# A change to a kernel

A Trainium2 kernel in Tile. Each change is traced through the code before it is run; then its result is given, and at the end why.

## The inputs

The reference program's inputs, by name, type and shape:

~~~text
x: float32 [4, 256, 56, 56]
L0_conv_w1: float32 [32, 256]
L0_conv_b1: float32 [32]
L0_conv_w2: float32 [32, 256]
L0_conv_b2: float32 [32]
L0_conv_w3: float32 [256, 256]
L0_conv_b3: float32 [256]
L0_conv_wp: float32 [2, 2]
L0_conv_bp: float32 [2]
L0_conv_bn1_g: float32 [34]
L0_conv_bn1_b: float32 [34]
L0_conv_bn1_m: float32 [34]
L0_conv_bn1_v: float32 [34]
L0_conv_cw1: float32 [32, 34]
L0_conv_bn2_g: float32 [32]
L0_conv_bn2_b: float32 [32]
L0_conv_bn2_m: float32 [32]
L0_conv_bn2_v: float32 [32]
L0_conv_cw2: float32 [32, 32]
L0_conv_cb2: float32 [32]
L1_attn_qkv_w: float32 [768, 256]
L1_attn_qkv_b: float32 [768]
L1_attn_proj_w: float32 [256, 256]
L1_attn_proj_b: float32 [256]
L1_ffn_attention_mask: float32 [8, 1, 1, 4096]
L1_ffn_wr: float32 [256, 1]
L1_ffn_br: float32 [1]
L1_ffn_w1: float32 [256, 1024]
L1_ffn_b1: float32 [1024]
L1_ffn_w2: float32 [1024, 256]
L1_ffn_b2: float32 [256]
~~~

## The kernel

This version passes the check below. Parts that the changes do not touch are left out, as marked.

~~~python
from contextlib import ExitStack
import concourse.bass as bass
import concourse.tile as tile
from concourse import mybir
from concourse._compat import with_exitstack
F32 = mybir.dt.float32
I32 = mybir.dt.int32
AF = mybir.ActivationFunctionType
ALU = mybir.AluOpType
AX = mybir.AxisListType
PSUM = bass.MemoryType.PSUM
DRAM = bass.MemoryType.DRAM
P = 128
NB = 4
C = 256
H = W = 56
HW = H * W
KS = 7
PAD = 3
KK = KS * KS
WP = W + 2 * PAD
REL = 32
SH = 8
BN_EPS = GN_EPS = 1e-5
LN_EPS = 1e-5
NH = 8
DH = 32
# ... lines 28 to 30 left out
TOPK = int(0.5 * HW) - 1
CH = 8 * W
NCH = HW // CH
NT = (HW + P - 1) // P
TB = 112
NTB = HW // TB
ROW_N = C + 4
SHIFTS = (28, 24, 20, 16, 12, 8, 4, 0)
COLS = (
# ... lines 40 to 48 left out
def bn_affine(nc, pool, par, n, eps, tag):
    s = pool.tile([n, 1], F32, tag=f"{tag}s", name=f"{tag}s")
    nc.scalar.activation(s, par[:, 3:4], AF.Sqrt, bias=eps)
    nc.vector.reciprocal(s, s)
    nc.vector.tensor_tensor(s, s, par[:, 0:1], ALU.mult)
    t = pool.tile([n, 1], F32, tag=f"{tag}t", name=f"{tag}t")
    nc.vector.tensor_tensor(t, s, par[:, 2:3], ALU.mult)
    nc.vector.tensor_tensor(t, par[:, 1:2], t, ALU.subtract)
    return s, t
ROW, COLUMN = 0, 1
SLOTS = (
    [(ki, 0, COLUMN, 4) for ki in range(KS)]
    + [(0, kj, ROW, 4) for kj in range(4, KS)]
# ... lines 62 to 93 stand in the diff
    dram = ctx.enter_context(tc.tile_pool(name="conv_dram", bufs=1, space=DRAM))
    x3d = dram.tile([NB, REL, NPL, PLANE], F32, name="x3d")
    a1d = dram.tile([NB, REL, HW], F32, name="a1d")
# ... lines 97 to 104 stand in the diff
    nc.scalar.dma_start(gavg, d["gavg"])
    w12 = const.tile([P, 2, 2 * REL], F32, name="w12")
    nc.scalar.dma_start(w12, d["w12T"].rearrange("(c p) o -> p c o", p=P))
    w3 = const.tile([P, 2, C], F32, name="w3")
    nc.scalar.dma_start(w3, d["w3T"].rearrange("(c p) o -> p c o", p=P))
    cw1 = const.tile([P, P], F32, name="cw1")
    nc.scalar.dma_start(cw1, d["cw1_diag"])
    cw1p = const.tile([8, P], F32, name="cw1p")
    nc.scalar.dma_start(cw1p, d["cw1_pos"])
    cw2 = const.tile([P, P], F32, name="cw2")
    nc.scalar.dma_start(cw2, d["cw2_diag"])
    turn = const.tile([P, 2, P], F32, name="turn")
    nc.scalar.dma_start(turn, d["turn"])
    same = const.tile([P, P], F32, name="same")
    nc.scalar.dma_start(same, d["same"])
    eps = const.tile([P, 1], F32, name="eps")
    nc.vector.memset(eps, GN_EPS)
# ... lines 122 to 127 stand in the diff
        sh12[REL : 2 * REL], s1[REL : 2 * REL], col("b2")[REL : 2 * REL], None, ALU.mult
    )
    mm = ctx.enter_context(tc.tile_pool(name="mm", bufs=3, space=PSUM))
# ... lines 131 to 145 stand in the diff
        mv = sp.tile([P, 2, 2], F32, tag="mv", name=f"mv{n}")
        ts = held.pop(("xa", n))
        for q in range(NCH):
            for c in range(2):
                ve.bn_stats(st[:, c, q], ts[q][:, c])
# ... lines 151 to 156 stand in the diff
        te.matmul(pm[:, 0:2], gavg, mv[:, :, 0], start=True, stop=True)
        yield
        gm = sp.tile([P, 2], F32, tag="gm", name=f"gm{n}")
        ve.tensor_copy(gm, pm[:, 0:2])
        dv = sp.tile([P, 2], F32, tag="dv", name=f"dv{n}")
        ve.tensor_tensor(dv, mv[:, :, 0], gm, ALU.subtract)
        ve.tensor_tensor(dv, dv, dv, ALU.mult)
        ve.tensor_tensor(dv, dv, mv[:, :, 1], ALU.add)
        pv = mm.tile([P, 512], F32, tag="mm", name=f"pv{n}")
        te.matmul(pv[:, 0:2], gavg, dv, start=True, stop=True)
        rs = sp.tile([P, 2], F32, tag="rs", name=f"rs{n}")
        se.activation(rs, pv[:, 0:2], AF.Sqrt, bias=eps)
        yield
        ve.reciprocal(rs, rs)
        sh = sp.tile([P, 2], F32, tag="sh", name=f"sh{n}")
        ve.scalar_tensor_tensor(sh, gm, -1.0, rs, ALU.mult, ALU.mult)
        held["norm", n] = sh, rs
# ... lines 174 to 196 stand in the diff
        less = pp.tile([8 * NS, 3 * FB4], F32, name="less")
# ... lines 198 to 206 stand in the diff
                at = b * FB4 + i * (W - PAD)
                src = bordersd[:, :, at : at + 1]
                nc.scalar.dma_start(
                    edge[:, b, :, :, i],
                    bass.AP(
                        src.tensor, src.offset,
# ... lines 213 to 245 stand in the diff
        f = slice(q * CH, (q + 1) * CH)
        at = f"{n}_{q}"
        t = held.pop(("xb", n, q))
        for c in range(2):
# ... lines 250 to 265 stand in the diff
        yield
        for g in range(2):
            pt = mm.tile([P, 512], F32, tag="mm", name=f"p3_{at}_{g}")
            for c in range(2):
                te.matmul(
                    pt[:, :CH], w3[:, c, g * P : (g + 1) * P], t[:, c],
                    start=c == 0, stop=c == 1,
# ... lines 273 to 343 stand in the diff
        return view(y[:pn], t * FB4 + PAD, [[W, (e - t) * RB], [1, INNER]])
# ... lines 345 to 357 stand in the diff
                a1[:pn].unsqueeze(1).to_broadcast([pn, m, RB, W]),
                bass.AP(
                    first.tensor, first.offset,
                    [list(first.ap[0]), [step, m], [WP, RB], [1, W]],
                ),
                ALU.subtract,
            )
        def bend(i):
            a, z = GROUPS[i]
            se.activation(y1[: size(a), a:z], y1[: size(a), a:z], AF.Relu)
        def hidden(t, e):
            p1 = p1s[t] = mm.tile([P, 512], F32, tag="mm", name=f"p1_{k}_{t}")
            n = (e - t) * RB * INNER
            te.matmul(
                p1[:, :n], cw1[: size(t)], inner(y1, t, e, size(t)),
                start=True, stop=border is None, skip_group_check=True,
            )
            if border is not None:
                te.matmul(
                    p1[:, :n], cw1p, inner(held.pop(("pos", k, t)), 0, e - t, 8),
                    start=False, stop=True, skip_group_check=True,
                )
# ... lines 380 to 388 stand in the diff
            t, e = HALVES[i]
            n = RB * 2 * PAD
            pn = size(t)
            be = p1s["placed", i] = yp.tile(
                [P, HALVES[0][1] * n], F32, tag="be", name=f"be_{k}_{i}", bufs=2
            )
            ve.scalar_tensor_tensor(
                be[:pn, : (e - t) * n], p1s.pop(("borders", i))[:pn, : (e - t) * n], s2[:pn],
                near[:pn, 1 if border is None else border, t * n : e * n],
                ALU.mult, ALU.add,
            )
        def bend_borders(i):
            t, e = HALVES[i]
            pn = size(t)
            n = RB * 2 * PAD
            se.activation(
                outer(y2, t, e, pn),
                p1s.pop(("placed", i))[:pn, : (e - t) * n].rearrange(
                    "p (r i w) -> p r i w", i=2, w=PAD
                ),
                AF.Relu,
# ... lines 410 to 417 stand in the diff
        def bend_more(t, e):
            p1 = p1s.pop(t)
            n = RB * INNER
            for a in range(t, e):
                pn = size(a)
                se.activation(
                    inner(y2, a, a + 1, pn),
                    p1[:pn, (a - t) * n : (a - t + 1) * n].rearrange("p (h w) -> p h w", w=INNER),
                    AF.Relu, bias=tb[:pn, a : a + 1], scale=s2[:pn],
                )
        def logits(t, e):
            p2 = p2s[t] = mm.tile([P, 2, 256], F32, tag="mm", name=f"p2_{k}_{t}")
# ... lines 430 to 433 left out
        def keep(t, e):
# ... lines 435 to 447 left out
        for i, pair in enumerate(pairs):
            yield "load_pos", 2 * i, load_pos, pair
            yield "hidden", 2 * i, hidden, pair
            yield "bend_more", 2 * i, bend_more, pair
            yield "logits", 2 * i, logits, pair
            yield "keep", 2 * i, keep, pair
    def softmax(k):
        lg = held["lg", k]
        z = zp.tile([P, 2, 256], F32, tag="z", name=f"z_{k}")
        mx = smp.tile([P, FB4], F32, tag="mx", name=f"mx_{k}")
        other = smp.tile([P, FB4], F32, tag="other", name=f"other_{k}", bufs=1)
        def begin():
            se.activation(z[:, :, :FB4], lg[:, 0:2], AF.Identity)
        def largest(*parts):
            for t, i, n in parts:
                m = z[: size(t), i : i + n, :FB4]
                ve.tensor_tensor(m, lg[: size(t), t : t + n], m, ALU.max)
        def split():
            se.activation(other, z[:, 1, :FB4], AF.Identity)
        def join():
            ve.tensor_tensor(mx, other, z[:, 0, :FB4], ALU.max)
        def turned(i):
            te.matmul(z[:, 1, :FB4], turn[:, i], mx, start=True, stop=True)
        def over_turned(i):
            ve.tensor_tensor(z[:, 1, :FB4] if i else mx, mx, z[:, 1, :FB4], ALU.max)
        def lower(a, e):
            pn = size(a)
            ve.tensor_tensor(
                lg[:pn, a:e], lg[:pn, a:e],
                z[:pn, 1:2, :FB4].to_broadcast([pn, e - a, FB4]), ALU.subtract,
            )
        def exponents(a, e):
            se.activation(lg[: size(a), a:e], lg[: size(a), a:e], AF.Exp)
        def add_up(a, e):
            if a == 0:
                held["zz", k] = zp.tile([P, 2, 256], F32, tag="zz", name=f"zz_{k}")
            for t in range(a, e):
                j = t % 4
                te.matmul(
                    held["zz", k][j * REL : (j + 1) * REL, 0, :FB4], same[: size(t), :REL],
                    lg[: size(t), t], start=t < 4, stop=t + 4 >= NS, skip_group_check=True,
                )
        def gather():
            zs = held["zs", k] = smp.tile([P, FB4], F32, tag="zs", name=f"zs_{k}")
            se.activation(zs, held["zz", k][:, 0, :FB4], AF.Identity)
        def spread():
            te.matmul(
                held["zz", k][:, 1, :FB4], same, held.pop(("zs", k)), start=True, stop=True
            )
        def invert():
            rz = held["rz", k] = smp.tile([P, FB4], F32, tag="rz", name=f"rz_{k}")
            ve.reciprocal(rz, held.pop(("zz", k))[:, 1, :FB4])
        yield "begin", 0, begin, ()
        yield "largest_0", 0, largest, ((2, 0, 2), (4, 0, 2), (6, 0, 2))
        yield "largest_1", 0, largest, ((8, 0, 2), (10, 0, 2), (12, 1, 1))
        yield "split", 0, split, ()
        yield "join", 0, join, ()
        for i in range(2):
            yield f"turned_{i}", 0, turned, (i,)
            yield f"over_{i}", 0, over_turned, (i,)
        for i, part in enumerate(((0, 5), (5, 10), (10, 13))):
            yield f"lower_{i}", 0, lower, part
            yield f"exp_{i}", 0, exponents, part
        yield "add_up_0", 0, add_up, (0, 4)
        yield "add_up_1", 0, add_up, (4, NS)
        yield "gather", 0, gather, ()
        yield "spread", 0, spread, ()
# ... lines 515 to 521 stand in the diff
            e = exp[t] = exps.tile([P, FB4], F32, tag="exp", name=f"exp_{k}_{t}")
# ... lines 523 to 534 stand in the diff
        def add(t):
            done.append(t)
            if len(done) == 1:
                held["acc", k] = accp.tile([P, 512], F32, tag="acc", name=f"acc_{k}")
            acc = held["acc", k]
            pr = made.pop(t)
            for j in range(4):
                te.matmul(
                    acc[j * REL : (j + 1) * REL, : 2 * FB4], same[: size(t), :REL],
                    pr[: size(t), 2 * j : 2 * j + 2], start=len(done) == 1,
                    stop=len(done) == NS, skip_group_check=True,
                )
        def divide():
            o = smp.tile([P, 2, FB4], F32, tag="o", name=f"o_{k}")
            ve.tensor_tensor(
                o, held.pop(("acc", k))[:, : 2 * FB4].rearrange("p (s f) -> p s f", s=2),
                held.pop(("rz", k)).unsqueeze(1).to_broadcast([P, 2, FB4]), ALU.mult,
            )
            held["o", k] = o
        def more():
            nc.gpsimd.tensor_tensor(xr, xr, held.pop(("o", k)), ALU.add)
        def store():
# ... lines 557 to 582 stand in the diff
            step, rank = AT[name]
            parts.setdefault(k * ROUND + step + late, []).append((rank, do, of))
# ... lines 585 to 595 stand in the diff
            if r - 1 in plan:
                n, q = plan[r - 1]
                if q < 0:
                    held["xa", n] = [load(n, q) for q in range(3)]
                else:
                    held["xb", n, q] = load(n, q)
        for make, first in ((relation, "differ"), (softmax, "begin"), (values, "weights")):
            k, off = divmod(step - AT[first][0], ROUND)
            if off == 0 and 0 <= k < nk:
                enter(k, make)
        for _, do, of in sorted(parts.pop(step, []), key=lambda p: p[0]):
            do(*of)
        side = [s for s in side if next(s, held) is not held]
    assert not parts and not side
class InOrder:
    def __init__(self, tc, engine):
        self.tc, self.engine = tc, engine
    def __getattr__(self, name):
        of = getattr(self.engine, name)
        return lambda *a, **k: self.tc.keep_in_program_order(of(*a, **k))
NP = DH * (DH - 1) // 2
NF = 512
# ... lines 618 to 624 stand in the diff
    tp = ctx.enter_context(tc.tile_pool(name="t", bufs=2))
    lnp = ctx.enter_context(tc.tile_pool(name="attn_ln", bufs=2))
    outp = ctx.enter_context(tc.tile_pool(name="attn_out", bufs=2))
    tkp = ctx.enter_context(tc.tile_pool(name="tokens", bufs=2))
    slp = ctx.enter_context(tc.tile_pool(name="select", bufs=1))
    mm = ctx.enter_context(tc.tile_pool(name="attn_mm", bufs=2, space=PSUM))
    accp = ctx.enter_context(tc.tile_pool(name="attn_acc", bufs=2, space=PSUM))
    sm = ctx.enter_context(tc.tile_pool(name="attn_sm", bufs=2, space=PSUM))
    inner = ctx.enter_context(ExitStack())
    xnp = inner.enter_context(tc.tile_pool(name="xn", bufs=2))
# ... lines 635 to 637 left out
    stp = inner.enter_context(tc.tile_pool(name="sums", bufs=1))
    qp = inner.enter_context(tc.tile_pool(name="q", bufs=2))
    ve, te, se, sy = (
        InOrder(tc, e) for e in (nc.vector, nc.tensor, nc.scalar, nc.sync)
    )
    par = const.tile([P, len(COLS)], F32, name="apar")
# ... lines 644 to 653 left out
    pairs = const.tile([P, NF], F32, name="pairs")
# ... lines 655 to 659 left out
    own = const.tile([P, 4, DH], F32, name="own")
# ... lines 661 to 665 left out
    mean_w = const.tile([P, P], F32, name="amean")
    nc.vector.memset(mean_w, 1.0 / C)
    eps = const.tile([P, 1], F32, name="aeps")
# ... lines 669 to 673 left out
    before = const.tile([TB, TB], F32, name="before")
# ... lines 675 to 688 left out
    xns, held, later = {}, {}, []
    def load(b, q, tag):
        t = tp.tile([P, 2, CH], F32, tag=tag, name=f"{tag}{b}_{q}")
        sy.dma_start(
            t, xs[b, :, q * CH : (q + 1) * CH].rearrange("(c p) f -> p c f", p=P)
        )
        return t
    def normalise(b, q):
        t = load(b, q, "t")
        yield
        p = sm.tile([P, 512], F32, tag="sm", name=f"mean_{b}_{q}")
        for c in range(2):
            te.matmul(p[:, :CH], mean_w, t[:, c], start=c == 0, stop=c == 1)
        xc = xns[b][:, :, q * CH : (q + 1) * CH]
        ve.tensor_tensor(xc, t, p[:, :CH].unsqueeze(1).to_broadcast([P, 2, CH]), ALU.subtract)
        sq = lnp.tile([P, 2, CH], F32, tag="sq", name=f"sq_{b}_{q}", bufs=1)
        se.activation(sq, xc, AF.Square)
        yield
        n = CH // 4
        p = sm.tile([P, 512], F32, tag="sm", name=f"var_{b}_{q}")
        for c in range(2):
            for j, r in enumerate(QUARTERS):
                te.matmul(
                    p[r, :n], mean_w[:, :DH], sq[:, c, j * n : (j + 1) * n],
                    start=c == 0, stop=c == 1, skip_group_check=True,
                )
        var = lnp.tile([P, n], F32, tag="var", name=f"var_{b}_{q}")
        ve.tensor_copy(var, p[:, :n])
        yield
        rs = lnp.tile([P, CH], F32, tag="rs", name=f"rs_{b}_{q}")
        r = lnp.tile([P, 4], F32, tag="dev", name=f"dev_{b}_{q}")
        sy.dma_start(
            r[:112],
            bass.AP(var.tensor, var.offset, [[var.ap[0][0] * DH, 4], [4, 28], [1, 4]]),
        )
        yield
        yield
        se.activation(r[:112], r[:112], AF.Sqrt, bias=eps[:112])
        yield
        ve.reciprocal(r[:112], r[:112])
        flat = dram.tile([1, CH], F32, tag="flat4", name=f"flat_{b}_{q}")
        sy.dma_start(flat.rearrange("r (a w) -> (r a) w", w=4), r[:112])
        sy.dma_start(rs, flat.to_broadcast([P, CH]))
        yield
        yield
        ve.tensor_tensor(xc, xc, rs.unsqueeze(1).to_broadcast([P, 2, CH]), ALU.mult)
    def keys(b, g):
        xn = xns[b]
        accs = accp.tile([P, 512], F32, tag="acc", name=f"accs_{b}_{g}")
        accq = accp.tile([P, 512], F32, tag="acc", name=f"accq_{b}_{g}")
        held["sums", b, g] = accs, accq
        vs, kts = {}, {}
        size = lambda m: min(P, HW - m * P)
# ... lines 742 to 763 left out
        def features(m):
            mn = size(m)
            kT = kts.pop(m)
            p = [
                mm.tile([P, 2, 512], F32, tag="mm", name=f"pf{i}_{b}_{g}_{m}") for i in range(2)
# ... lines 769 to 778 left out
        def add(m, phi):
            mn = size(m)
            v, ls = vs.pop(m), lss[m % NKV]
            first, last = m == 0, m == NT - 1
# ... lines 783 to 801 left out
        waiting = None
        for m in range(NT):
            phi = features(m)
            if waiting:
                add(*waiting)
# ... lines 807 to 812 left out
        add(*waiting)
    def coefficients(b, g):
        at = f"{b}_{g}"
# ... lines 816 to 822 left out
        line = cp.tile([P, 1], F32, tag="line", name=f"line_{at}")
# ... lines 824 to 875 left out
        gram, line = held["form", b, g]
# ... lines 877 to 895 left out
    def queries(b):
        def add(q, g, k, phi):
            cf, cd = held["coef", b, g]
            if k == 0:
                held["acc"] = accp.tile([P, 512], F32, tag="acc", name=f"acc_{b}_{q}_{g}")
            acc = held["acc"]
# ... lines 902 to 916 left out
        waiting = None
        for q in range(NCH):
            for g in range(2):
# ... lines 920 to 924 left out
                for k in range(FB):
                    qT = held["q", b, q][0]
                    p = [
                        mm.tile([P, 2, 512], F32, tag="mm", name=f"pg{k}{i}_{b}_{q}_{g}")
# ... lines 929 to 936 left out
                    for i in range(2):
                        se.activation(
                            phi[:, 2 * i : 2 * i + 2, :CH], p[i][:, :, :CH], AF.Square,
                            bias=unit[:, int(k == FB - 1) : int(k == FB - 1) + 1],
                        )
                    if waiting:
                        add(*waiting)
                    waiting = q, g, k, phi
                    yield
        add(*waiting)
    def divide(b, q, g, av):
# ... lines 948 to 968 left out
        for h, to in enumerate(QUARTERS):
# ... lines 970 to 977 left out
    def tokens_out(b, q, both):
        t = load(b, q, "tr")
        if q == 0:
            held["rows", b] = slp.tile([TB, NTB, ROW_N], F32, tag="rows", name=f"rows_{b}")
            held["w", b] = slp.tile([TB, NTB], F32, tag="w", name=f"w_{b}", bufs=2)
        rows = held["rows", b][:, q * 4 : q * 4 + 4]
# ... lines 984 to 1006 left out
        dev = tkp.tile([TB, 4], F32, tag="dev", name=f"devt_{b}_{q}")
# ... lines 1008 to 1035 left out
    def select(b):
        rows, w = held.pop(("rows", b)), held.pop(("w", b))
# ... lines 1038 to 1077 left out
            sums = slp.tile([NTB, TB], F32, tag="blocks", name=f"blocks{name}_{b}")
# ... lines 1079 to 1084 left out
        more, equal = small(NTB, "more"), small(NTB, "equal")
# ... lines 1086 to 1091 left out
        te.matmul(p, ones, per, start=True, stop=True)
# ... lines 1093 to 1108 left out
        to = small(NTB, "to", I32)
# ... lines 1110 to 1114 left out
        for m in range(NTB):
            nc.gpsimd.indirect_dma_start(
                us[b], bass.IndirectOffsetOnAxis(ap=to[:, m : m + 1], axis=0), rows[:, m], None
            )
            if m % 2:
                yield
    def aside():
        later[:] = [s for s in later if next(s, held) is not held]
    def run(steps):
        for _ in steps:
# ... lines 1125 to 1135 stand in the diff
        for g in range(2):
            run(keys(b, g))
            later.append(coefficients(b, g))
            aside()
        later.append(project(b, 0))
        for _ in range(5):
            aside()
        run(queries(b))
    inner.close()
    fp = ctx.enter_context(tc.tile_pool(name="ffn", bufs=2))
# ... lines 1146 to 1151 left out
    blocks = (TOPK + TB - 1) // TB
    parts = [(b, m, min(4, blocks - m)) for b in range(NB) for m in range(0, blocks, 4)]
    def fetch(i):
        b, m, k = parts[i]
        rows = fp.tile([TB, 4, ROW_N], F32, tag="rows", name=f"frows_{i}", bufs=3)
# ... lines 1157 to 1160 left out
    def turn(i):
        k = parts[i][2]
        rows = held["part", i]
        p = mm.tile([P, 2, 512], F32, tag="mm", name=f"ft_{i}")
# ... lines 1165 to 1173 left out
    def first(i):
# ... lines 1175 to 1178 left out
            p = mm.tile([P, 2, 512], F32, tag="mm", name=f"ph_{i}_{f}")
# ... lines 1180 to 1190 left out
    def second(i):
        k = parts[i][2]
        rows, h = held.pop(("part", i)), held.pop(("h", i))
# ... lines 1194 to 1200 left out
            p = accp.tile([P, 2, C], F32, tag="acc", name=f"py_{i}_{m}")
# ... lines 1202 to 1225 left out
    for i in range(len(parts) + 1):
# ... lines 1227 to 1230 left out
        if i + 2 < len(parts):
            while later and parts[i + 2][0] == NB - 1:
                aside()
            fetch(i + 2)
        if i < len(parts):
            run(first(i))
    while later:
        aside()
def tile_hybrid(tc: tile.TileContext, d, out: bass.AP):
# ... lines 1240 to 1247 stand in the diff
    n = np.arange(NP)
    eye = np.eye(DH, dtype=np.float32)
    pairs = np.zeros((DH, NF), np.float32)
    pairs[i, n] = pairs[j, n] = 1
    to_sq = np.zeros((NF, DH), np.float32)
# ... lines 1253 to 1263 left out
    own = np.zeros((P, 4, DH), np.float32)
    own[np.arange(P), np.arange(P) // DH] = 1
    return {
        "pairs": np.tile(pairs, (4, 1)),
# ... lines 1268 to 1273 left out
def layouts(inputs):
# ... lines 1275 to 1302 left out
        return np.pad(lin, PAD, mode="reflect")
    def places(i, j):
# ... lines 1305 to 1307 left out
    loc_from = np.zeros((NS, 4, 2, 3 * FB4), np.float32)
    for t, (ki, kj, way, taps) in enumerate(SLOTS):
# ... lines 1310 to 1312 left out
    cw1 = c("cw1")
    return {
# ... lines 1315 to 1324 left out
        "same": np.tile(np.eye(REL, dtype=np.float32), (4, 4)),
# ... lines 1326 to 1365 left out
~~~

## The check

Each version is built for the chip and then run in the instruction-level simulator with its race detector on. The run must end, and the outputs must be finite and agree with the reference within bounds. A version can fail by a data race, a semaphore race, a deadlock, NaN or inf, wrong values, a read of memory that it has not written, or a refusal by the build. The simulator fills memory that was never written with NaN and refuses most reads of bytes that still belong to an earlier tile. Tile gives a tile its slot at its first write; tiles of one tag take their slots in the order in which the code first writes them, while other ready work may be reordered; a deadlock over slots is found when the kernel is built.

## Change 1, to the kernel above

~~~diff
--- before.py
+++ after.py
@@ -62,32 +62,34 @@
     + [(ki, 4, COLUMN, 3) for ki in range(4, KS)]
 )
 NS = len(SLOTS)
+ORDER = [0, 1, 2, 3, 4, 5, 6, 10, 11, 12, 7, 8, 9]
 POOLS = [1, 3, 5, 7, 9]
-OURS = [t for t in range(NS) if t not in POOLS]
+OURS = [i for i in range(NS) if i not in POOLS]
 GROUPS = [(0, 4), (4, 7), (7, 10), (10, 13)]
 HALVES = [(0, 10), (10, 13)]
 INNER = W - 2 * PAD
 RB = 4
 ROUND = 14
+KEPT = 12
+RING = KEPT + 3
+QUADS = (H + 2 * PAD + 3) // 4
 FB4 = RB * W
 AT = {
-    "load_relation": (-14, 0), "load_values": (14, 0),
-    "differ": (-4, 9), "bend": (-2, 8), "load_pos": (-3, 0), "hidden": (0, 6),
-    "borders_0": (0, 9), "place_borders_0": (1, 5), "bend_borders_0": (2, 2),
-    "borders_1": (9, 7), "place_borders_1": (10, 5), "bend_borders_1": (11, 5),
-    "bend_more": (1, 6), "logits": (3, 5), "keep": (4, 5),
-    "begin": (16, 8), "largest_0": (17, 7), "largest_1": (19, 7), "split": (20, 7),
-    "join": (21, 7), "turned_0": (22, 1), "over_0": (22, 7), "turned_1": (23, 4),
-    "over_1": (23, 7), "lower_0": (23, 7), "exp_0": (24, 8), "lower_1": (25, 7),
-    "exp_1": (26, 8), "lower_2": (25, 7), "exp_2": (26, 8), "add_up_0": (26, 8),
-    "add_up_1": (27, 8), "gather": (28, 7), "spread": (29, 7), "invert": (29, 8),
-    "weights": (27, 2), "ours": (28, 3), "add_ours": (29, 4), "pools": (27, 3),
-    "add_pools": (30, 4), "divide": (42, 0), "more": (42, 0), "store": (46, 0),
+    "load_relation": (-13, 0), "load_first": (24, 0), "load_values": (29, 0), "differ": (-4, 7),
+    "bend": (5, 4), "load_pos": (0, 0), "hidden": (6, 5), "borders_0": (6, 4),
+    "place_borders_0": (7, 3), "bend_borders_0": (8, 3), "borders_1": (12, 4),
+    "place_borders_1": (13, 3), "bend_borders_1": (14, 3), "bend_more": (7, 5), "logits": (10, 3),
+    "keep": (10, 4), "begin": (23, 7), "largest_0": (24, 0), "largest_1": (26, 2), "split": (28, 4),
+    "join": (28, 8), "turned_0": (29, 8), "over_0": (30, 5), "turned_1": (30, 9), "over_1": (31, 3),
+    "lower_0": (31, 7), "exp_0": (32, 3), "lower_1": (33, 9), "exp_1": (34, 1), "lower_2": (33, 0),
+    "exp_2": (34, 1), "add_up_0": (34, 6), "add_up_1": (34, 7), "gather": (35, 0),
+    "spread": (35, 9), "invert": (36, 9), "weights": (32, 7), "ours": (34, 0), "add_ours": (35, 5),
+    "pools": (33, 2), "add_pools": (38, 1), "divide": (48, 9), "more": (49, 0), "store": (55, 6),
 }
 PLANE = WP * WP
 NPL = SH + 1
 @with_exitstack
-def conv_layer(ctx: ExitStack, tc: tile.TileContext, d, xs: bass.AP):
+def conv_layer(ctx: ExitStack, tc: tile.TileContext, d, xs: bass.AP, ln0: bass.AP):
     nc = tc.nc
     x = d["x"]
     const = ctx.enter_context(tc.tile_pool(name="conv_const", bufs=1))
@@ -97,8 +99,19 @@
     posd = dram.tile([8, NS, 3 * FB4], F32, name="posd")
     bordersd = dram.tile([8, NS, 3 * FB4], F32, name="bordersd")
     insided = dram.tile([8, NS], F32, name="insided")
+    ve, te, se, sy = (
+        InOrder(tc, e) for e in (nc.vector, nc.tensor, nc.scalar, nc.sync)
+    )
+    whole_image = lambda a, n: a[n].rearrange("(c p) f -> p c f", p=P)
+    chunk = lambda q: slice(q * CH, (q + 1) * CH)
+    opening = ctx.enter_context(ExitStack())
+    x0 = opening.enter_context(tc.tile_pool(name="first", bufs=1, side="right")).tile(
+        [P, 2, HW], F32, name="x0"
+    )
+    for q in range(NCH):
+        sy.dma_start(x0[:, :, chunk(q)], whole_image(x, 0)[:, :, chunk(q)])
     par = const.tile([P, len(COLS)], F32, name="par")
-    nc.sync.dma_start(par, d["par"])
+    nc.scalar.dma_start(par, d["par"])
     pposs = const.tile([8 * NS, 7], F32, name="pposs")
     nc.scalar.dma_start(pposs, d["par_pos"])
     gavg = const.tile([P, P], F32, name="gavg")
@@ -122,6 +135,7 @@
     col = lambda name: par[:, COL[name] : COL[name] + 1]
     s1, t1 = bn_affine(nc, const, par[:, 0:4], P, eps, "bn1")
     s2, t2 = bn_affine(nc, const, par[:, 4:8], P, eps, "bn2")
+    sp1, tp1 = bn_affine(nc, const, pposs, 8 * NS, eps[: 8 * NS], "bnp")
     sh12 = const.tile([P, 1], F32, name="sh12")
     nc.vector.tensor_scalar(sh12[:REL], s1[:REL], col("b1")[:REL], t1[:REL], ALU.mult, ALU.add)
     nc.vector.tensor_scalar(
@@ -131,15 +145,10 @@
     xqp = ctx.enter_context(tc.tile_pool(name="xq", bufs=3))
     sp = ctx.enter_context(tc.tile_pool(name="pre_small", bufs=2))
     stp = ctx.enter_context(tc.tile_pool(name="stag", bufs=1))
-    ve, te, se, sy = (
-        InOrder(tc, e) for e in (nc.vector, nc.tensor, nc.scalar, nc.sync)
-    )
     held = {}
     def load(n, q):
         t = xqp.tile([P, 2, CH], F32, tag="xq", name=f"xq{n}_{q}")
-        sy.dma_start(
-            t, x[n].rearrange("(c p) f -> p c f", p=P)[:, :, q * CH : (q + 1) * CH]
-        )
+        sy.dma_start(t, whole_image(x, n)[:, :, chunk(q)])
         return t
     def statistics(n):
         st = sp.tile([P, 2, NCH, 6], F32, tag="st", name=f"st{n}")
@@ -151,6 +160,7 @@
             if len(ts) < NCH:
                 ts.append(load(n, len(ts)))
             yield
+        yield
         for c in range(2):
             ve.bn_aggr(mv[:, c], st[:, c].rearrange("p q s -> p (q s)"))
         pm = mm.tile([P, 512], F32, tag="mm", name=f"pm{n}")
@@ -174,23 +184,27 @@
     def whole(steps):
         for _ in steps:
             pass
-    held["xa", 0] = [load(0, q) for q in range(3)]
+    held["xa", 0] = [x0[:, :, chunk(q)] for q in range(NCH)]
     tb = const.tile([P, NS], F32, name="tb")
     near = const.tile([P, 3, NS * RB * 2 * PAD], F32, name="near")
-    with tc.tile_pool(name="pos", bufs=1) as pp:
-        loc = pp.tile([8 * NS, 2, 2, 3 * FB4], F32, name="loc")
-        nc.scalar.dma_start(
-            loc[:, :, 0], d["loc_at"].unsqueeze(0).to_broadcast([8 * NS, 2, 3 * FB4])
-        )
-        for j in range(2):
-            nc.scalar.dma_start(loc[j * 4 * NS : (j + 1) * 4 * NS, :, 1], d["loc_from"])
+    pp = opening.enter_context(tc.tile_pool(name="pos", bufs=1))
+    loc = pp.tile([8 * NS, 2, 2, 3 * FB4], F32, name="loc")
+    nc.scalar.dma_start(
+        loc[:, :, 0], d["loc_at"].unsqueeze(0).to_broadcast([8 * NS, 2, 3 * FB4])
+    )
+    for j in range(2):
+        nc.scalar.dma_start(loc[j * 4 * NS : (j + 1) * 4 * NS, :, 1], d["loc_from"])
+    whole(statistics(0))
+    def positions():
         pl = pp.tile([8 * NS, 2, 3 * FB4], F32, name="pl")
         ve.tensor_scalar(pl, loc[:, 0], pposs[:, 4:5], None, ALU.mult)
+        yield
         ve.scalar_tensor_tensor(pl, loc[:, 1], pposs[:, 5:6], pl, ALU.mult, ALU.add)
+        yield
         ve.tensor_scalar(pl, pl, pposs[:, 6:7], None, ALU.add)
-        sp1, tp1 = bn_affine(nc, const, pposs, 8 * NS, eps[: 8 * NS], "bnp")
         cen = pp.tile([8 * NS, 3 * FB4], F32, name="cen")
         ve.tensor_tensor(cen, pl[:, 0], pl[:, 1], ALU.subtract)
+        yield
         se.activation(cen, cen, AF.Relu, bias=tp1, scale=sp1)
         inside = pp.tile([8 * NS, 1], F32, name="inside")
         ve.tensor_copy(inside, cen[:, FB4 + W // 2 : FB4 + W // 2 + 1])
@@ -198,9 +212,11 @@
         ve.tensor_scalar(less, cen, inside, None, ALU.subtract)
         for j in range(2):
             r = slice(j * 4 * NS, (j + 1) * 4 * NS)
+            nc.sync.dma_start(insided.rearrange("(g j) t -> j t g", j=2)[j], inside[r])
             nc.scalar.dma_start(bordersd.rearrange("(g j) t f -> j t g f", j=2)[j], cen[r])
-            nc.scalar.dma_start(posd.rearrange("(g j) t f -> j t g f", j=2)[j], less[r])
-            nc.scalar.dma_start(insided.rearrange("(g j) t -> j t g", j=2)[j], inside[r])
+            nc.sync.dma_start(posd.rearrange("(g j) t f -> j t g f", j=2)[j], less[r])
+        at8 = pp.tile([8, NS], F32, name="at8")
+        nc.sync.dma_start(at8, insided)
         edge = pp.tile([8, 3, NS, RB, 2, PAD], F32, name="edge")
         for b in range(3):
             for i in range(2):
@@ -213,33 +229,19 @@
                         [list(src.ap[0]), list(src.ap[1]), [W, RB], [1, PAD]],
                     ),
                 )
-        at8 = pp.tile([8, NS], F32, name="at8")
-        nc.scalar.dma_start(at8, insided)
-        whole(statistics(0))
+        for _ in range(10):
+            yield
         pt = mm.tile([P, 512], F32, tag="mm", name="pinside")
         te.matmul(pt[:, :NS], cw1p, at8, start=True, stop=True)
         ve.tensor_scalar(tb, pt[:, :NS], s2, t2, ALU.mult, ALU.add)
+        n = NS * RB * 2 * PAD
         for b in range(3):
             pt = mm.tile([P, 512], F32, tag="mm", name=f"pnear{b}")
-            n = NS * RB * 2 * PAD
             te.matmul(
                 pt[:, :n], cw1p, edge[:, b].rearrange("p t h i w -> p (t h i w)"),
                 start=True, stop=True,
             )
             ve.tensor_scalar(near[:, b], pt[:, :n], s2, t2, ALU.mult, ALU.add)
-    ap = ctx.enter_context(tc.tile_pool(name="a12", bufs=3))
-    x3p = ctx.enter_context(tc.tile_pool(name="x3", bufs=2))
-    xrp = ctx.enter_context(tc.tile_pool(name="xr", bufs=3))
-    lp = ctx.enter_context(tc.tile_pool(name="logits", bufs=3))
-    yp = ctx.enter_context(tc.tile_pool(name="y", bufs=2))
-    prod = ctx.enter_context(tc.tile_pool(name="prod", bufs=4))
-    smp = ctx.enter_context(tc.tile_pool(name="soft", bufs=2))
-    exps = ctx.enter_context(tc.tile_pool(name="exps", bufs=2, space=PSUM))
-    accp = ctx.enter_context(tc.tile_pool(name="acc", bufs=1, space=PSUM))
-    zp = ctx.enter_context(tc.tile_pool(name="z", bufs=1, space=PSUM))
-    y1 = yp.tile([P, NS, FB4], F32, name="y1", bufs=1)
-    y2 = yp.tile([P, NS, FB4], F32, name="y2", bufs=1)
-    blocks = [(n, b) for n in range(NB) for b in range(H // RB)]
     second = slice(REL, 2 * REL)
     def planes(n, q):
         sh, rs = held["norm", n]
@@ -250,16 +252,21 @@
             se.activation(
                 t[:, c], t[:, c], AF.Identity, bias=sh[:, c : c + 1], scale=rs[:, c : c + 1]
             )
+        issue = [sy, se] if n == 0 and q < 2 else [sy]
         yield
         pt = mm.tile([P, 512], F32, tag="mm", name=f"p12_{at}")
         for c in range(2):
             te.matmul(pt[: 2 * REL, :CH], w12[:, c], t[:, c], start=c == 0, stop=c == 1)
         yield
-        a1 = stp.tile([REL, CH], F32, tag="a1s", name=f"a1s{at}")
+        pool = pp if (n, q) == (0, 1) else stp
+        a1 = pool.tile([REL, CH], F32, tag="a1s", name=f"a1s{at}")
         se.activation(a1, pt[:REL, :CH], AF.Identity, bias=sh12[:REL], scale=s1[:REL])
-        stag = stp.tile([P, 3, 8, WP], F32, tag="stag", name=f"stag{at}")
+        over, under = PAD * (q == 0), PAD * (q == NCH - 1)
+        n_rows = over + 8 + under
+        stag = pool.tile([P, 3, 8 + PAD, WP], F32, tag="stag", name=f"stag{at}")
+        own = slice(over, over + 8)
         se.activation(
-            stag[second, 2, :, PAD : PAD + W],
+            stag[second, 2, own, PAD : PAD + W],
             pt[second, :CH].rearrange("p (h w) -> p h w", w=W),
             AF.Identity, bias=sh12[second], scale=s1[second],
         )
@@ -273,71 +280,125 @@
                 )
             yield
             ve.tensor_scalar(
-                stag[:, g, :, PAD : PAD + W],
+                stag[:, g, own, PAD : PAD + W],
                 pt[:, :CH].rearrange("p (h w) -> p h w", w=W),
                 col(f"b3_{g}"), None, ALU.add,
             )
-        rows = stag[:, :2].rearrange("p a h w -> p (a h) w")
-        for r in (rows, stag[second, 2]):
+        for r in (stag[:, :2], stag[second, 2:]):
             for i in range(PAD):
                 for to, of in ((i, 2 * PAD - i), (WP - 1 - i, WP - 1 - 2 * PAD + i)):
-                    se.activation(r[:, :, to : to + 1], r[:, :, of : of + 1], AF.Identity)
+                    se.activation(
+                        r[:, :, own, to : to + 1], r[:, :, own, of : of + 1], AF.Identity
+                    )
+            for i in range(over):
+                se.activation(r[:, :, i], r[:, :, 2 * PAD - i], AF.Identity)
+            for i in range(under):
+                se.activation(r[:, :, 8 + i], r[:, :, 6 - i], AF.Identity)
             yield
-        yield
-        sy.dma_start(a1d[n, :, f], a1)
-        places = [(slice(0, 8), slice(PAD + 8 * q, PAD + 8 * q + 8))]
-        for i in range(1, PAD + 1):
-            if q == 0:
-                places.append((slice(i, i + 1), slice(PAD - i, PAD - i + 1)))
-            if q == NCH - 1:
-                places.append((slice(7 - i, 8 - i), slice(PAD + H - 1 + i, PAD + H + i)))
-        to_planes = x3d[n].rearrange("l s (h w) -> l s h w", w=WP)
-        for of, to in places:
-            for g in range(2):
-                sy.dma_start(
-                    to_planes[:, 4 * g : 4 * g + 4, to].rearrange("l s h w -> s l (h w)"),
-                    stag[:, g, of].rearrange("p h w -> p (h w)"),
-                )
-            sy.dma_start(to_planes[:, SH, to], stag[second, 2, of])
+        for _ in range(1 if n == 0 and q < 2 else 3):
+            yield
+        at = (PAD + 8 * q - over) * WP
+        to = x3d[n, :, :, at : at + n_rows * WP]
+        pairs = [
+            (to[:, SH], stag[second, 2, :n_rows].rearrange("p h w -> p (h w)")),
+            (a1d[n, :, f], a1),
+        ]
+        for g in range(2):
+            pairs.append((
+                to[:, 4 * g : 4 * g + 4].rearrange("l s f -> s l f"),
+                stag[:, g, :n_rows].rearrange("p h w -> p (h w)"),
+            ))
+        for i, (to, of) in enumerate(pairs):
+            issue[i % len(issue)].dma_start(to, of)
+    for q in range(2):
+        held["xb", 0, q] = x0[:, :, chunk(q)]
+    starts = [planes(0, 0), planes(0, 1), positions()]
+    while starts:
+        starts = [s for s in starts if next(s, held) is not held]
+    opening.close()
+    ap = ctx.enter_context(tc.tile_pool(name="a12", bufs=2))
+    x3p = ctx.enter_context(tc.tile_pool(name="x3", bufs=2))
+    xrp = ctx.enter_context(tc.tile_pool(name="xr", bufs=3))
+    lp = ctx.enter_context(tc.tile_pool(name="logits", bufs=3))
+    yp = ctx.enter_context(tc.tile_pool(name="y", bufs=2))
+    prod = ctx.enter_context(tc.tile_pool(name="prod", bufs=4))
+    smp = ctx.enter_context(tc.tile_pool(name="soft", bufs=2))
+    lnp = ctx.enter_context(tc.tile_pool(name="ln0", bufs=1))
+    mean_w = const.tile([P, P], F32, name="mean_w")
+    nc.vector.memset(mean_w, 1.0 / C)
+    lneps = const.tile([P, 1], F32, name="lneps")
+    nc.vector.memset(lneps, LN_EPS)
+    exps = ctx.enter_context(tc.tile_pool(name="exps", bufs=2, space=PSUM))
+    accp = ctx.enter_context(tc.tile_pool(name="acc", bufs=1, space=PSUM))
+    zp = ctx.enter_context(tc.tile_pool(name="z", bufs=1, space=PSUM))
+    y1s = [yp.tile([P, NS, FB4], F32, name=f"y1_{i}", bufs=1) for i in range(2)]
+    y2 = yp.tile([P, NS, FB4], F32, name="y2", bufs=1)
+    xc = x3p.tile([P, SH, RING, WP], F32, name="xc", bufs=1)
+    ac = ap.tile([P, 1, RING, WP], F32, name="ac", bufs=1)
+    blocks = [(n, b) for n in range(NB) for b in range(H // RB)]
     quarters = lambda a, n, j: a[n].rearrange("(l j s) f -> j l s f", j=4, s=2)[j]
-    def shifted(n, b, c, w, which):
-        for way, t, rows in ((COLUMN, c, RB + 2 * PAD), (ROW, w, RB)):
+    def rows_kept(n, quads, ring, which, issue):
+        todo, quads = [], list(quads)
+        while quads:
+            at = (QUADS * n + quads[0]) * 4 % KEPT
+            m = min(len(quads), (KEPT - at) // 4)
+            rows = min(4 * m, WP - 4 * quads[0])
+            todo.append((at, 4 * quads[0], rows))
+            quads = quads[m:]
+        for at, r, rows in list(todo):
+            if at == 0:
+                todo.append((KEPT, r, min(rows, RING - KEPT)))
+        for at, r, rows in todo:
             for g in range(4):
-                off = b * RB * WP + (g * WP if way == ROW else g)
-                size = rows * WP - (0 if way == ROW else g)
-                sy.dma_start(
-                    t[g * REL : (g + 1) * REL].rearrange("p s h w -> p s (h w)")[:, :, :size],
-                    x3d[n, :, which, off : off + size],
-                )
-    def patch(c, w, t, which):
+                size = rows * WP - g
+                issue[g % len(issue)].dma_start(
+                    ring[g * REL : (g + 1) * REL].rearrange("p s h w -> p s (h w)")[
+                        :, :, at * WP : at * WP + size
+                    ],
+                    x3d[n, :, which, r * WP + g : r * WP + g + size],
+                )
+    def rows_shifted(n, b, w, which, issue):
+        for g in range(4):
+            off = (b * RB + g) * WP
+            issue[g % len(issue)].dma_start(
+                w[g * REL : (g + 1) * REL].rearrange("p s h w -> p s (h w)"),
+                x3d[n, :, which, off : off + RB * WP],
+            )
+    def patch(k, ring, w, t, which):
         ki, kj, way, taps = SLOTS[t]
-        a = w if way == ROW else c
-        r = 0 if way == ROW else ki
+        n, b = blocks[k]
+        a = w if way == ROW else ring
+        r = 0 if way == ROW else (4 * (QUADS * n + b) + ki) % KEPT
         return a[: taps * REL, which, r : r + RB, kj : kj + W]
+    def load_first(k):
+        n, b = blocks[k]
+        rows_kept(n, [b + 2 if b else 0], xc, slice(0, SH), [sy])
     def load_values(k):
         n, b = blocks[k]
-        xc = x3p.tile([P, SH, RB + 2 * PAD, WP], F32, tag="xc", name=f"xc_{k}")
+        if b == 0:
+            rows_kept(n, (1, 2), xc, slice(0, SH), [sy])
         xw = x3p.tile([P, SH, RB, WP], F32, tag="xw", name=f"xw_{k}")
-        shifted(n, b, xc, xw, slice(0, SH))
+        rows_shifted(n, b, xw, slice(0, SH), [sy])
         xr = xrp.tile([P, 2, FB4], F32, tag="xr", name=f"xr_{k}")
         for j in range(4):
             sy.dma_start(
                 xr[j * REL : (j + 1) * REL],
                 quarters(x, n, j)[:, :, b * FB4 : (b + 1) * FB4],
             )
-        held["x", k] = xc, xw, xr
+        held["x", k] = xw, xr
     def load_relation(k):
         n, b = blocks[k]
-        ac = ap.tile([P, 1, RB + 2 * PAD, WP], F32, tag="ac", name=f"ac_{k}")
-        aw = ap.tile([P, 1, RB, WP], F32, tag="aw", name=f"aw_{k}")
-        shifted(n, b, ac, aw, slice(SH, NPL))
+        issue = [sy, se] if k == 0 else [sy]
         a1 = ap.tile([P, RB, W], F32, tag="a1", name=f"a1_{k}")
         src = a1d[n, :, b * FB4 : (b + 1) * FB4]
-        sy.dma_start(
+        issue[-1].dma_start(
             a1.rearrange("p h w -> p (h w)"),
             bass.AP(src.tensor, src.offset, [[0, 4], [HW, REL], [1, FB4]]),
         )
-        held["a", k] = ac, aw, a1
+        rows_kept(n, [b + 2] if b else range(3), ac, slice(SH, NPL), issue)
+        aw = ap.tile([P, 1, RB, WP], F32, tag="aw", name=f"aw_{k}")
+        rows_shifted(n, b, aw, slice(SH, NPL), issue)
+        held["a", k] = aw, a1
     size = lambda t: SLOTS[t][3] * REL
     pairs = [(t, min(t + 2, NS)) for t in range(0, NS, 2)]
     def inner(y, t, e, pn):
@@ -345,13 +406,14 @@
     def outer(y, t, e, pn):
         return view(y[:pn], t * FB4, [[W, (e - t) * RB], [W - PAD, 2], [1, PAD]])
     def relation(k):
-        ac, aw, a1 = held.pop(("a", k))
+        aw, a1 = held.pop(("a", k))
         border = {0: 0, H // RB - 1: 2}.get(blocks[k][1])
+        y1 = y1s[k % 2]
         p1s, p2s = {}, {}
         def differ(i):
             a, z = GROUPS[i]
             m, pn = z - a, size(a)
-            first = patch(ac, aw, a, 0)
+            first = patch(k, ac, aw, a, 0)
             step = 1 if SLOTS[a][2] == ROW else WP
             nc.gpsimd.tensor_tensor(
                 y1[:pn, a:z].rearrange("p t (h w) -> p t h w", w=W),
@@ -380,9 +442,8 @@
         def borders(i):
             t, e = HALVES[i]
             p1 = p1s["borders", i] = mm.tile([P, 512], F32, tag="mm", name=f"pb_{k}_{i}")
-            n = RB * 2 * PAD
             te.matmul(
-                p1[:, : (e - t) * n], cw1[: size(t)], outer(y1, t, e, size(t)),
+                p1[:, : (e - t) * RB * 2 * PAD], cw1[: size(t)], outer(y1, t, e, size(t)),
                 start=True, stop=True,
             )
         def place_borders(i):
@@ -410,8 +471,8 @@
             )
         def load_pos(t, e):
             if border is not None:
-                pos = yp.tile([8, 2, FB4], F32, tag="pos", name=f"pos_{k}_{t}", bufs=3)
-                sy.dma_start(
+                pos = yp.tile([8, 2, FB4], F32, tag="pos", name=f"pos_{k}_{t}", bufs=2)
+                se.dma_start(
                     pos[:, : e - t], posd[:, t:e, border * FB4 : (border + 1) * FB4]
                 )
                 held["pos", k, t] = pos
@@ -515,7 +576,7 @@
         yield "invert", 0, invert, ()
     def values(k):
         n, b = blocks[k]
-        xc, xw, xr = held.pop(("x", k))
+        xw, xr = held.pop(("x", k))
         lg = held.pop(("lg", k))
         exp, made, done = {}, {}, []
         def weights(t):
@@ -523,12 +584,12 @@
             se.activation(e[: size(t)], lg[: size(t), t], AF.Identity)
         def product(t):
             pn = size(t)
-            ours = t in OURS
+            ours = ORDER.index(t) in OURS
             w = exp.pop(t)[:pn] if ours else lg[:pn, t]
             pr = made[t] = prod.tile([P, SH, FB4], F32, tag="pr", name=f"pr_{k}_{t}")
             (ve if ours else nc.gpsimd).tensor_tensor(
                 pr[:pn].rearrange("p s (h w) -> p s h w", w=W),
-                patch(xc, xw, t, slice(0, SH)),
+                patch(k, xc, xw, t, slice(0, SH)),
                 w.rearrange("p (h w) -> p h w", w=W).unsqueeze(1).to_broadcast([pn, SH, RB, W]),
                 ALU.mult,
             )
@@ -557,26 +618,55 @@
             f = slice(b * FB4, (b + 1) * FB4)
             for j in range(4):
                 sy.dma_start(quarters(xs, n, j)[:, :, f], xr[j * REL : (j + 1) * REL])
-        for i, t in enumerate(OURS):
-            yield "weights", OURS[i - 1] + 1 if i else 0, weights, (t,)
-            yield "ours", t, product, (t,)
-            yield "add_ours", t, add, (t,)
-        for t in POOLS:
-            yield "pools", t, product, (t,)
-            yield "add_pools", t, add, (t,)
+        for i, at in enumerate(OURS):
+            of = (ORDER[at],)
+            yield "weights", OURS[i - 1] + 1 if i else 0, weights, of
+            yield "ours", at, product, of
+            yield "add_ours", at, add, of
+        for at in POOLS:
+            of = (ORDER[at],)
+            yield "pools", at, product, of
+            yield "add_pools", at, add, of
         yield "divide", 0, divide, ()
         yield "more", 0, more, ()
         yield "store", 0, store, ()
-    for q in range(2):
-        held["xb", 0, q] = load(0, q)
-    for q in range(2):
-        whole(planes(0, q))
-    held["xb", 0, 2] = load(0, 2)
+    def ready(q):
+        t = lnp.tile([P, 2, CH], F32, tag="t", name=f"lt_{q}")
+        sy.dma_start(t, whole_image(xs, 0)[:, :, chunk(q)])
+        for _ in range(4):
+            yield
+        p = mm.tile([P, 512], F32, tag="mm", name=f"lmean_{q}")
+        for c in range(2):
+            te.matmul(p[:, :CH], mean_w, t[:, c], start=c == 0, stop=c == 1)
+        yield
+        for c in range(2):
+            ve.tensor_tensor(t[:, c], t[:, c], p[:, :CH], ALU.subtract)
+        yield
+        dev = lnp.tile([P, CH], F32, tag="dev", name=f"ldev_{q}")
+        se.activation(dev, t[:, 0], AF.Square)
+        sq = lnp.tile([P, CH], F32, tag="sq", name=f"lsq_{q}")
+        se.activation(sq, t[:, 1], AF.Square)
+        yield
+        p = mm.tile([P, 512], F32, tag="mm", name=f"lvar_{q}")
+        for c, a in enumerate((dev, sq)):
+            te.matmul(p[:, :CH], mean_w, a, start=c == 0, stop=c == 1)
+        yield
+        se.activation(dev, p[:, :CH], AF.Sqrt, bias=lneps)
+        yield
+        for i in range(4):
+            r = slice(i * CH // 4, (i + 1) * CH // 4)
+            ve.reciprocal(dev[:, r], dev[:, r])
+            yield
+        nc.gpsimd.tensor_tensor(t, t, dev.unsqueeze(1).to_broadcast([P, 2, CH]), ALU.mult)
+        yield
+        yield
+        sy.dma_start(ln0.rearrange("(c p) f -> p c f", p=P)[:, :, chunk(q)], t)
     nk = len(blocks)
     plan = {q - 4: (0, q) for q in range(2, NCH)}
     for n in range(1, NB):
         first = max((n - 1) * (H // RB), NCH - 4)
         plan.update({first + 1 + q: (n, q) for q in range(-1, NCH)})
+    layer_norm = {2 * q + 8: q for q in range(NCH)}
     parts = {}
     def enter(k, make):
         for name, late, do, of in make(k):
@@ -585,11 +675,16 @@
     side = []
     for step in range(-ROUND, nk * ROUND + AT["store"][0] + 1):
         r, at = divmod(step, ROUND)
-        for name, do in (("load_relation", load_relation), ("load_values", load_values)):
+        for name, do in (
+            ("load_relation", load_relation), ("load_first", load_first),
+            ("load_values", load_values),
+        ):
             k, off = divmod(step - AT[name][0], ROUND)
             if off == 0 and 0 <= k < nk:
                 do(k)
         if at == 0:
+            if r in layer_norm:
+                side.append(ready(layer_norm[r]))
             if r - 2 in plan:
                 n, q = plan[r - 2]
                 side.append(statistics(n) if q < 0 else planes(n, q))
@@ -618,7 +713,9 @@
 FB = NF // P
 LS = 2 * DH + 1
 @with_exitstack
-def attn_ffn_layers(ctx: ExitStack, tc: tile.TileContext, d, xs: bass.AP, us, out: bass.AP):
+def attn_ffn_layers(
+    ctx: ExitStack, tc: tile.TileContext, d, xs: bass.AP, ln0: bass.AP, us, out: bass.AP
+):
     nc = tc.nc
     const = ctx.enter_context(tc.tile_pool(name="attn_const", bufs=1))
     dram = ctx.enter_context(tc.tile_pool(name="attn_dram", bufs=3, space=DRAM))
@@ -1125,11 +1222,8 @@
             aside()
     xns[0] = xnp.tile([P, 2, HW], F32, tag="xn", name="xn_0")
     for q in range(NCH):
-        later.append(normalise(0, q))
-        for _ in range(2):
-            aside()
-    while later:
-        aside()
+        f = slice(q * CH, (q + 1) * CH)
+        sy.dma_start(xns[0][:, :, f], ln0.rearrange("(c p) f -> p c f", p=P)[:, :, f])
     for b in range(NB):
         if b + 1 < NB:
             xns[b + 1] = xnp.tile([P, 2, HW], F32, tag="xn", name=f"xn_{b + 1}")
@@ -1240,8 +1334,9 @@
     with tc.tile_pool(name="scratch", bufs=1, space=DRAM) as dram:
         xs = dram.tile([NB, C, HW], F32, name="xs")
         us = [dram.tile([HW, ROW_N], F32, name=f"us{b}") for b in range(NB)]
-        conv_layer(tc, d, xs)
-        attn_ffn_layers(tc, d, xs, us, out)
+        ln0 = dram.tile([C, HW], F32, name="ln0")
+        conv_layer(tc, d, xs, ln0)
+        attn_ffn_layers(tc, d, xs, ln0, us, out)
 def pair_constants():
     import numpy as np
     i, j = np.triu_indices(DH, 1)
~~~

### Trace

1. The hunks in order:
 - ORDER, KEPT=12, RING=15 and QUADS=16 are added; AT is re-timed. `conv_layer` gains `ln0`.
 - `x0` (25088 B) and `pp` sit on the `opening` stack; `positions` becomes a generator.
 - `planes` mirrors rows inside `stag` and writes once per group.
 - Rings `xc` and `ac` replace the tags `xc` and `ac`. `y1` is doubled, and `ready` uses `mm` banks.
 - `pos` goes from `bufs=3` on `sy` to `bufs=2` on `se`.
 - Products follow ORDER. The attention layer reads `ln0` into `xns[0]`.

2. Opening. `held["xa", 0]` holds seven slices of `x0`, each written by `sy.dma_start(x0[:, :, chunk(q)]...)`. `statistics(0)` reads them before `planes(0, 0)` normalises in place. `opening.close()` releases `pp` and `first`, each last on its own side. For (0,1), `stag` and `a1s` come from `pp`, so the two generators do not share those slots. Closed by `pool = pp if (n, q) == (0, 1) else stp`.

3. `stag` rows. For q=0, `own` is 3..10, and row i takes row 6-i, the reflection. For q=6, row 8+i takes row 6-i, which is image row 54-i. The write starts at (3+48)*62 and spans 11 rows, ending at row 62 exactly. Every row in `:n_rows` has been written.

4. Ring addresses. Block b needs padded rows 4b..4b+9, hence quads b..b+2. For n=0, b=0: at=0, 12 rows, and mirror rows 12..14. For n=1: at=4 with 8 rows, then at=0 with 4 and the mirror. For n=2: at=8, then at=0 with 8 rows and a mirror of 3. Group (0,4) at r=8 spans rows 8..14, inside RING. Quad 15 has 2 rows; block 13 at ki=6 has r=10 and reads 10..13, so two mirror rows are enough. Does the short `size = rows * WP - g` leave a column that is read? With kj=4 there are three taps, so g≤2, and the last column read is 59, which is written. This closes.

5. Ring overwrite in `xc`. `load_first(k)` at 24 replaces the first quad of block k-1. Its readers, ki 0..3, stand at 20, 20, 22 and 22. At an image boundary quads 1 and 2 wait until 29, while the last ring reader (position 9, a pool) stands at 28. Positions 10..12 read `xw`. Closed.

6. Ring overwrite in `ac`. `load_relation(14)` replaces all three quads at 14k-13. The `late` values of `differ` are in lines left out. The passing AT limits group 2 if `borders_0` has no late of its own; group 3 remains undetermined. No finding rests on this.

7. `x3d` producers. `planes(0, 2)` starts at step 0 and emits its DMAs on its eleventh turn, step 10. Row 19 is first read by `load_relation(2)` at step 15. `planes(0, 3)` writes at 24, and `load_relation(4)` reads at 43. The order is correct.

8. `mm`, three banks. At offset 4 the live tiles are a `planes` tile, `hidden` and the mean of `ready`, which is three; `planes` reads its old tile before it writes the next one. At offset 7 `place_borders_0` and `bend_more` come before the variance matmul. No fourth tile is live.

9. `exps` and `prod`. Weights for positions 10, 11 and 12 come at 41, 43 and 44/7; the product of position 10 at 44/0 frees its bank first. `prod` peaks at four at step 38 (positions 1, 3, 4, 5), and position 1 goes at 39/1. At 45 positions 7, 9, 10 and 11 are four. Within the bufs. `accp` is read at 48/9 and next written at 49/5.

10. `y1s` tags. Could the two tiles fall into one bufs=1 tag? The two tiles are given different names, `name=f"y1_{i}"`, so they likely take two tags. Closed.

11. `pos`. The lines are `pos = yp.tile([8, 2, FB4], F32, tag="pos", ..., bufs=2)` and `se.dma_start(pos[:, : e - t], ...)`. The yields are `"load_pos", 2 * i` and `"hidden", 2 * i`, with AT (0, 0) and (6, 5). For k=0, b=0, `border` is 0, so the loads are real:
 - step 0, rank 0: pos_0_0 takes slot one;
 - step 2, rank 0: pos_0_2 takes slot two;
 - step 4, rank 0: pos_0_4 needs pos_0_0 released;
 - step 6, rank 5: `hidden(0, 2)` pops pos_0_0 and its `cw1p` matmul reads it, the only reader.
 Three tiles are wanted by step 4 and none is free. The passing timing was (-3,0) against (0,6): at most two tiles live before the first release, in three slots.

12. Does the late slot only delay the load, or close a cycle? `se` is `InOrder`, whose `__getattr__` passes every call, `dma_start` included, through `keep_in_program_order`. So ACT instructions written after the pos_0_4 load stay behind it. `hidden(0, 2)` multiplies `inner(y1, 0, 2, ...)`, which `bend(0)` writes by `se.activation(y1[...], ..., AF.Relu)`. AT puts `bend` at (5, 4) plus its hidden late.

13. Could a negative late put `bend(0)` before step 4, rank 0? In the passing AT `differ` is (-4, 9) and `bend` (-2, 8). `relation` is entered at step -4, and `differ(0)` is emitted no earlier than -4, rank 9. Its bend must follow, so it stood at -3 or later, which means a late of at least -1. Now that gives at least step 4, rank 4, and the sort on rank still puts `load_pos` at rank 0 ahead. `te` is in order too, and the first matmul of `hidden` needs the same bend.
 The cycle: the pos_0_4 load waits for pos_0_0's release; the release waits for the `cw1p` matmul; the matmul follows `bend(0)`; `bend(0)` stands behind the load on ACT. On `sy` the load would not have stood ahead of `bend`.

14. Remaining places. `ready(q)` starts at round 2q+8: for q=0, step 112. `store` of block 1 is at 69, so `xs` rows 0..7 are written. For q=6, round 20 is step 280; block 13 stores at 237. `ln0` is fully written before `xns[0]` loads. All new GpSimd operands are in SBUF.

15. Weighing. The ring, the banks and `ln0` close. The `ac` boundary cannot be settled, but it would only give wrong values at run time. The `pos` cycle arises in block 0 on every schedule and is met when slots are given out in the build, so it comes first. The forecast is a deadlock over the slots of tag `pos`.

Verdict before the run: it deadlocks (chance of passing: 5 in 100).

### Result

The version deadlocked.

~~~text
DeadlockException: Deadlock detected!
Tile pos_0_4_392 (needed by I-393, InstDMACopy from kernel.py::710) is waiting for a slot of tag 'pos' of pool 'y' (bufs=2); all of that tag's slots are held by pos_0_0_361, pos_0_2_383.
If the tiles on a line above must be live at the same time, raise bufs= for their tag or give some of them another tag.
  line 1457, in kernel: with tile.TileContext(nc) as tc:
~~~

## Trying a fix

Steps 11 to 13 found it: pos_0_4_392 wants one of the two slots of tag 'pos', held by pos_0_0_361 and pos_0_2_383. The repair must place load i+2 after hidden i, so `"load_pos"` must start at step 3, with no added SBUF.

~~~diff
--- before.py
+++ after.py
@@ -77,5 +77,5 @@
 AT = {
     "load_relation": (-13, 0), "load_first": (24, 0), "load_values": (29, 0), "differ": (-4, 7),
-    "bend": (5, 4), "load_pos": (0, 0), "hidden": (6, 5), "borders_0": (6, 4),
+    "bend": (5, 4), "load_pos": (3, 0), "hidden": (6, 5), "borders_0": (6, 4),
     "place_borders_0": (7, 3), "bend_borders_0": (8, 3), "borders_1": (12, 4),
     "place_borders_1": (13, 3), "bend_borders_1": (14, 3), "bend_more": (7, 5), "logits": (10, 3),
~~~

Loads now stand at 3, 5 and 7, and `hidden(0, 2)` at 6, rank 5, so each load's slot wait looks back to an earlier matmul and at most two tiles live. Seven pairs two steps apart fill one round of 14, so adjacent border blocks keep this spacing. Each load still precedes its reader and no bytes are added. The remaining risk is a fault hidden behind the deadlock, such as the `ac` boundary, whose lates are left out. Chance of passing: 88 in 100.

The patched version gave wrong values.

~~~text
output 0 (4, 256, 56, 56): relative error 1.634e-01 (under 2e-2 is asked for); farthest at (0, 153, 42, 1): -22.05828285217285 for -0.07220596075057983
~~~

### A second try, on top of the first

The run shows the `pos` deadlock gone; it had hidden wrong values. The farthest point is image 0, row 42, column 1, one of the outer columns. `borders(0)` multiplies `outer(y1, 0, 10, ...)`, so it needs `bend(0)` to `bend(2)`. Before, a bend two steps late stood at (0, 8), ahead of `borders_0` (0, 9); from (5, 4) it stands at 7, after (6, 4). Likely the left-out late of group 2 is 2. The old table allows group 3 up to 10, so `bend` must start by (2, 3) for `borders_1` (12, 4). The like slip is in `ac`: at an image boundary step 14k+1 replaces all quads, perhaps before block k's `differ(3)`. Starting `load_relation` at -6 clears those lates and still precedes `differ` at -4.

~~~diff
--- before.py
+++ after.py
@@ -76,6 +76,6 @@
 FB4 = RB * W
 AT = {
-    "load_relation": (-13, 0), "load_first": (24, 0), "load_values": (29, 0), "differ": (-4, 7),
-    "bend": (5, 4), "load_pos": (3, 0), "hidden": (6, 5), "borders_0": (6, 4),
+    "load_relation": (-6, 0), "load_first": (24, 0), "load_values": (29, 0), "differ": (-4, 7),
+    "bend": (2, 3), "load_pos": (3, 0), "hidden": (6, 5), "borders_0": (6, 4),
     "place_borders_0": (7, 3), "bend_borders_0": (8, 3), "borders_1": (12, 4),
     "place_borders_1": (13, 3), "bend_borders_1": (14, 3), "bend_more": (7, 5), "logits": (10, 3),
~~~

With late 2, `bend(2)` stands at (4, 3), and even late 10 gives (12, 3), ahead of `borders_1`. The gap from `differ` stays wider than before. The ring is reloaded at 14k+8, after every difference of block k that the old table allows and two steps before block k+1's first. No space or slot is added, and every wait looks back. The lates are inferred from the passing table, so a wrong value from another place is the main risk. Chance of passing: 77 in 100.

The patched version passed the check.

The patched version passed but was not run on a chip. The last run does not single out the order of `bend` and `borders_0`, since two entries moved at once; that order, and the late of 2 that would break it, remain inferred from left-out lines. The column of the farthest point is weak evidence, because the output is taken after the attention layer. The two uses of "must" in the first try are too strong: in two slots any start from step 3 to step 6 puts load i+2 after `hidden` i and each load ahead of its reader, and `bufs=4` would also break the cycle if SBUF had room for the two more slots. "`bend` must start by (2, 3)" holds only if the late of group 3 is 10. The two tries together remove the deadlock and the wrong values; the `load_relation` move was not tested alone, may be unneeded, and gives up seven steps of lead.

## Why change 1 failed

Slots plus program order decide the deadlock: a wait for a slot must not lead to an instruction written behind it on the same in-order engine. The rule comes from `InOrder` and the message. The passing kernel was protected by `sy`, `bufs=3` and loads only three steps ahead of `hidden`, so at most two tiles preceded the first release.

The second fault is one of dataflow. Tile keeps the order in which the code writes a read and a write of the same bytes. A matmul written before a `bend` therefore reads what `differ` left in `y1`: written, finite values without the `Relu`. No wait or race shows this; only the comparison of outputs does. The old table likely protected these lines by a narrow margin. That `bend` was the line at fault is inferred, as its offsets are left out and `load_relation` moved in the same try.

On a chip. The build stops while the instructions are being ordered, so no program exists and nothing reaches a chip.

The trace in hindsight. The forecast of a deadlock over tag `pos` was right. Steps 11 to 13 decided it, and the message names the tiles that step 11 counted.

Step 13 bounded an unseen offset from the earlier timing, and the bound holds. The trace did not compare the last bend of each half with `borders_0` and `borders_1`; the wrong values after the first try likely came from there. Step 6 rested on left-out lines, and the runs do not settle it: the patched version moved `load_relation` together with `bend`. Its bound on group 2 was beside the point, because slots 7 to 9 are `ROW` slots and read `aw`, not the ring. Step 10 inferred the tags of `y1s` from their names.

To carry over. When a load moves onto another engine kept in program order, its lead over its consumer grows or its slots are cut, count the tiles written before the first release. Then check that no instruction the release depends on stands behind the blocked load on that engine. When a table of steps is re-timed, also check each reader against its latest producer, offsets included: where the same tile already holds written bytes, a read written too early takes the old values without any error.
